# A change to a kernel

A Trainium2 kernel in raw Bass. Each change is traced through the code before it is run; then its result is given, and at the end why.

## The inputs

From the reference program:

~~~python
kernel_name = 'mk_adaln_attn_ffn_d1_seqx_r8_8e0554'
~~~

The reference program's inputs, by name, type and shape:

~~~text
x: float32 [32, 32, 512]
cond_128: float32 [32, 128]
fside_S_0: float32 [32]
L0_cond_W0: float32 [128, 128]
L0_cond_b0: float32 [128]
L0_cond_W1: float32 [128, 128]
L0_cond_b1: float32 [128]
L0_cond_W2: float32 [128, 8]
L0_cond_b2: float32 [8]
L0_cond_weight: float32 [8, 32, 32, 1]
L0_cond_bias_k: float32 [8, 32]
L0_attn_w1: float32 [512, 512]
L0_attn_w2: float32 [512, 512]
L0_attn_b2: float32 [512]
L0_attn_sparse_mask: float32 [512, 512]
L0_cond2_weight: float32 [32, 8, 9]
L0_cond2_c_weight: float32 [32, 128]
L0_ffn_W_org: float32 [512, 512]
L0_ffn_lora_down: float32 [8, 512, 64]
L0_ffn_lora_up: float32 [8, 64, 512]
L0_ffn_lora_keys: float32 [8, 128]
L0_ffn_Wq: float32 [128, 512]
~~~

## The kernel

This version passes the check below. Parts that the changes do not touch are left out, as marked.

~~~python
from contextlib import ExitStack
import concourse.bass as bass
from concourse import mybir
ALU = mybir.AluOpType
ACT = mybir.ActivationFunctionType
AX = mybir.AxisListType
F32 = mybir.dt.float32
F32R = mybir.dt.float32r
P = 128
B, C, L = 32, 32, 512
NT = B * C // P
BT = P // C
Q = L // P
KC, TAPS, GROUPS, PAD = 8, 9, 4, 4
E, R = 8, 64
RC = R // Q
HID = 128
PG = C // GROUPS
RP = P // PG
M = L // RP
EDGE = TAPS - 1 - PAD
TG = 2
NG = NT // TG
NH = NT // 2
BG = TG * BT
NTG = TG * P
ROUTER_SCALE = 1.0 / (C * float(P) ** 0.5)
_PACK = [("emb_t", B), ("w0", HID), ("b0", 1), ("w1", HID), ("b1", 1), ("w2", KC), ("b2", KC),
         ("keys_t", E), ("ctx_w_t", C), ("ctx_bias", GROUPS), ("bias_k", C)]
_CONST = [("eye", B), ("batch_rows", P), ("batch_tile", NT), ("own_block", BT)]
def columns(parts):
    at, out = 0, {}
    for name, n in parts:
        out[name] = (at, at + n)
        at += n
    return out, at
PACK, PACK_N = columns(_PACK)
CONST, CONST_N = columns(_CONST)
def adaln_attn_ffn(nc, x, small, const, kernels_k, attn_w1, attn_w2t, mask, attn_b2, wq, conv_w, edge_w,
                   ffn_w, lora_down, lora_up, out):
    with ExitStack() as ctx:
        def sb(name, shape, dt=F32):
            return ctx.enter_context(nc.sbuf_tensor(name, shape, dt))
        def sem(name):
            return ctx.enter_context(nc.semaphore(name))
# ... lines 46 to 49 left out
        kernels_sb = sb("kernels_sb", [P, C, KC])
        wq_sb = sb("wq_sb", [P, L])
        conv_raw = sb("conv_raw", [P, 2, L])
# ... lines 53 to 66 left out
        x1 = sb("x1", [P, NT, L])
# ... lines 68 to 78 left out
        mix = sb("mix", [P, NT, C, BT])
        mix_rows = sb("mix_rows", [P, NT, C])
        mix_bias = sb("mix_bias", [P, NT, P])
        ctx_w_rep = sb("ctx_w_rep", [P, GROUPS, RP, PG])
        ctx_sb = sb("ctx_sb", [P, GROUPS, B])
        att_rows = sb("att_rows", [P, NT, KC])
# ... lines 85 to 94 left out
        att_t = sb("att_t", [KC, B])
# ... lines 96 to 103 left out
        mix_prod = y_gelu[:, :, :].rearrange("p a b -> p (a b)").rearrange("p (t o k) -> p t o k", t=NT, k=KC)
        down_raw, ffn_raw, up_raw = w1_raw, w2_raw, w1_raw
        z32 = mask_sb[:, 0:2, :].rearrange("p a b -> p (a b)").rearrange("p (q n) -> p q n", q=Q)
        h32 = mask_sb[:, 2:4, :].rearrange("p a b -> p (a b)").rearrange("p (q n) -> p q n", q=Q)
        def operand(t):
            return t[:, 0:2, :].rearrange("p a b -> p (a b)").rearrange("p (q n) -> p q n", q=Q)
# ... lines 110 to 112 left out
        ER = EDGE * PG
        def edge_view(row, first):
            return edge[row:row + ER].rearrange("p u (c m) -> p (u c) m", m=M)[:, :, first:first + M - 1]
        def main_view(t, row, first):
            return t[row:row + ER].rearrange("p u (c m) -> p (u c) m", m=M)[:, :, first:first + M - 1]
        spilled = nc.dram_tensor("spilled", (NT, RP, P, M), F32, kind="Internal").ap()
        def half(v):
            return slice(v * L // 2, (v + 1) * L // 2)
        def part(name, rows=P):
            a, b = PACK[name]
            return small_sb[0:rows, a:b]
        def cpart(name, rows=P):
            a, b = CONST[name]
            return const_sb[0:rows, a:b]
        bank = [ctx.enter_context(nc.psum_tensor(f"bank{i}", [P, L], F32)) for i in range(8)]
# ... lines 128 to 130 left out
        last_ps = (bank[1], bank[2])
        cond_ps, h_ps = bank[4:6], bank[4:6]
        ctx_ps = bank[4][:, 0:GROUPS * B]
        bias_ps = bank[6:8]
        mlp_ps = router_ps = bank[6]
        h1_ps, h2_ps, logits_ps = mlp_ps[:, 0:B], mlp_ps[:, B:2 * B], mlp_ps[0:B, 2 * B:2 * B + KC]
        att_t_ps, att_rows_ps = mlp_ps[0:KC, 96:96 + B], mlp_ps[:, 128:128 + NT * KC]
        keys_ps, coef_ps = bank[7][:, 0:Q * E], bank[7][:, 0:BG]
        small_in, const_in, kernels_in, wq_in = sem("small_in"), sem("const_in"), sem("kernels_in"), sem("wq_in")
        conv_in, b2_in, mask_in, x1_in = sem("conv_in"), sem("b2_in"), sem("mask_in"), sem("x1_in")
        conv_w_ok = sem("conv_w_ok")
        w1_in = [sem(f"w1_in{d}") for d in range(Q)]
        w2_in = [sem(f"w2_in{d}") for d in range(Q)]
        down_in, ffn_in, up_in = sem("down_in"), sem("ffn_in"), sem("up_in")
        x_slot_in = [sem(f"x_slot_in{u}") for u in range(2)]
        w1_hi_ok, w1_lo_ok = sem("w1_hi_ok"), sem("w1_lo_ok")
        w2_hi_ok, w2_lo_ok = sem("w2_hi_ok"), sem("w2_lo_ok")
        ones_ok, zeros_ok = sem("ones_ok"), sem("zeros_ok")
        mlp_mm = sem("mlp_mm")
        gelus = sem("gelus")
        soft = sem("soft")
        att_exp_ok, att_mm = sem("att_exp_ok"), sem("att_mm")
        bias_terms, bias_mm, ctx_terms, ctx_mm = sem("bias_terms"), sem("bias_mm"), sem("ctx_terms"), sem("ctx_mm")
        ctx_ok, bias_ok, keys_mm, keys_ok, mix_ok = sem("ctx_ok"), sem("bias_ok"), sem("keys_mm"), sem("keys_ok"), sem("mix_ok")
        mix_step, mix_sums = sem("mix_step"), sem("mix_sums")
        s_mm, s_hi_ok, s_lo_ok = sem("s_mm"), sem("s_hi_ok"), sem("s_lo_ok")
# ... lines 157 to 170 left out
        def _(sp):
            sp.dma_start(small_sb[:, :], small).then_inc(small_in, 16)
            for d in range(Q):
                sp.dma_start(w1_raw[:, d, :], attn_w1[d]).then_inc(w1_in[d], 16)
                sp.dma_start(w2_raw[:, d, :], attn_w2t[d]).then_inc(w2_in[d], 16)
                if d == 1:
                    sp.dma_start(const_sb[:, :], const).then_inc(const_in, 16)
                    sp.dma_start(kernels_sb[:, :, :], kernels_k).then_inc(kernels_in, 16)
            sp.dma_start(mask_sb[:, :, :], mask).then_inc(mask_in, 16)
            for u in range(2):
                sp.dma_start(x_slot[:, u, :], x[u]).then_inc(x_slot_in[u], 16)
            sp.dma_start(b2_sb[:, :], attn_b2).then_inc(b2_in, 16)
            sp.dma_start(wq_sb[:, :], wq).then_inc(wq_in, 16)
            sp.dma_start(x1[:, :, :], x.rearrange("t p l -> p t l")).then_inc(x1_in, 16)
            sp.dma_start(conv_raw[:, 0, :], conv_w).then_inc(conv_in, 16)
            sp.dma_start(conv_raw[:, 1, :], edge_w).then_inc(conv_in, 16)
            def load_slot(t, u):
                sp.wait_ge(cond_mm, t - 1)
                sp.dma_start(x_slot[:, u, :], x[bass.ds(t, 1)].rearrange("t p l -> (t p) l")).then_inc(x_slot_in[u], 16)
            def spill(t):
                sp.wait_ge(mix_then_x1, t + 2)
                sp.dma_start(spilled[bass.ds(t, 1)].rearrange("t r p m -> p (t r) m"),
                             x1[:, bass.ds(t, 1), :].rearrange("p t (r m) -> p (t r) m", r=RP)).then_inc(spill_ok, 16)
            def regroup(g):
                sp.wait_ge(spill_ok, g * TG * 16 + TG * 16)
                for u in range(TG):
                    t = g * TG + u
                    sp.dma_start(main32[:, u, :], spilled[bass.ds(t, 1)].rearrange("t r (i c) m -> (t r i) (c m)", i=PG)
                                 ).then_inc(main_in, 16)
            def store(t):
                sp.wait_ge(out_ok, t + 1)
                sp.dma_start(out[bass.ds(t, 1)].rearrange("t p l -> (t p) l"), x1[:, bass.ds(t, 1), :].rearrange("p t l -> p (t l)")).then_inc(out_stored, 16)
            load_slot(2, 0)
            load_slot(3, 1)
            for t in range(3):
                load_slot(t + 4, t % 2)
                spill(t)
                if t == 1:
                    sp.wait_ge(s_hi_ok, Q)
                    sp.wait_ge(s_lo_ok, Q)
                    regroup(0)
            load_slot(NT - 1, 1)
            spill(3)
            sp.wait_ge(prep_hi, 3)
# ... lines 215 to 226 left out
            for v in range(2):
                sp.wait_ge(out_ok, NT + v)
                sp.dma_start(out[NT - 1, :, half(v)], x1[:, NT - 1, half(v)]).then_inc(out_stored, 16)
            sp.wait_ge(out_stored, 16 * (NT + 1))
        @block.gpsimd
        def _(pool):
            nc.gpsimd.memset(ones[:, :], 1.0).then_inc(ones_ok, 1)
            for d in range(Q):
                pool.wait_ge(w2_hi_ok, d + 1)
                nc.gpsimd.tensor_tensor(w2_lo[:, d, :], w2_raw[:, d, :], w2_hi[:, d, :].bitcast(F32), ALU.subtract).then_inc(w2_lo_ok, 1)
            def lo_parts(raw, hi, lo, hi_ok, done):
                for d in range(Q):
                    pool.wait_ge(hi_ok, d + 1)
                    nc.gpsimd.tensor_tensor(lo[:, d, :], raw[:, d, :], hi[:, d, :].bitcast(F32), ALU.subtract).then_inc(done, 1)
            pool.wait_ge(mix_step, 1)
            pool.wait_ge(kernels_in, 16)
            pool.wait_ge(const_in, 16)
            nc.gpsimd.tensor_tensor(mix_prod[:, NH:NT], att_rows[:, NH:NT, :].unsqueeze(2).broadcast_to([P, NH, C, KC]),
                                    kernels_sb[:, :, :].unsqueeze(1).broadcast_to([P, NH, C, KC]),
                                    ALU.mult).then_inc(mix_sums, 1)
            n, left = 1, KC // 2
            while left:
                pool.wait_ge(mix_sums, n)
                sums = mix_prod[:, NH:NT, :, 0:left] if left > 1 else mix_rows[:, NH:NT, :].unsqueeze(3)
                nc.gpsimd.tensor_tensor(sums, mix_prod[:, NH:NT, :, 0:left], mix_prod[:, NH:NT, :, left:2 * left],
                                        ALU.add).then_inc(mix_sums, 1)
                n, left = n + 1, left // 2
            pool.wait_ge(mix_sums, n)
            nc.gpsimd.tensor_tensor(mix[:, NH:NT], mix_rows[:, NH:NT, :].unsqueeze(3).broadcast_to([P, NH, C, BT]),
                                    cpart("own_block").unsqueeze(1).unsqueeze(1).broadcast_to([P, NH, C, BT]),
                                    ALU.mult).then_inc(mix_then_x1, 1)
            pool.wait_ge(w1_hi_ok, Q)
            pool.wait_ge(w1_lo_ok, Q)
            pool.dma_start(down_raw[:, :, :], lora_down).then_inc(down_in, 16)
            pool.wait_ge(w2_hi_ok, Q)
            pool.wait_ge(w2_lo_ok, Q)
            pool.dma_start(ffn_raw[:, :, :], ffn_w).then_inc(ffn_in, 16)
            pool.wait_ge(conv_in, 32)
            nc.gpsimd.tensor_copy(conv_hi[:, 0, :], conv_raw[:, 0, :]).then_inc(split_hi, 1)
            nc.gpsimd.tensor_copy(conv_hi[:, 1, :], conv_raw[:, 1, :]).then_inc(split_hi, 1)
            pool.wait_ge(split_hi, 2)
            nc.gpsimd.tensor_tensor(conv_lo[:, 0, :], conv_raw[:, 0, :], conv_hi[:, 0, :].bitcast(F32), ALU.subtract).then_inc(conv_w_ok, 1)
            nc.gpsimd.tensor_tensor(conv_lo[0:2 * ER, 1, :], conv_raw[0:2 * ER, 1, :], conv_hi[0:2 * ER, 1, :].bitcast(F32),
                                    ALU.subtract).then_inc(conv_w_ok, 1)
            pool.wait_ge(s_mm, Q)
            nc.gpsimd.memset(edge.bitcast(F32), 0.0).then_inc(zeros_ok, 1)
            lo_parts(down_raw, down_hi, down_lo, down_hi_ok, down_ok)
            pool.wait_ge(down_ok, Q)
            pool.dma_start(up_raw[:, :, :], lora_up).then_inc(up_in, 16)
            lo_parts(ffn_raw, ffn_hi, ffn_lo, ffn_hi_ok, ffn_ok)
            lo_parts(up_raw, up_hi, up_lo, up_hi_ok, up_ok)
        @block.scalar
        def _(act):
            def load_table(func, n):
                nc.scalar.activation(table_dummy[:, n:n + 1], ones[0:1, 0:1], func)
            act.wait_ge(ones_ok, 1)
            load_table(ACT.Gelu, 0)
            def w1_part(d):
                act.wait_ge(w1_in[d], 16)
                nc.scalar.copy(w1_hi[:, d, :], w1_raw[:, d, :]).then_inc(w1_hi_ok, 1)
            act.wait_ge(small_in, 16)
            act.wait_ge(mlp_mm, 1)
            nc.scalar.activation(h1[:, :], h1_ps, ACT.Gelu, bias=part("b0")).then_inc(gelus, 1)
            w1_part(0)
            act.wait_ge(mlp_mm, 2)
            nc.scalar.activation(h2[:, :], h2_ps, ACT.Gelu, bias=part("b1")).then_inc(gelus, 1)
            w1_part(1)
            load_table(ACT.Exp, 1)
            w1_part(2)
            act.wait_ge(soft, 3)
            nc.scalar.activation(att_exp[:, :], logits[:, :], ACT.Exp, accum_out=att_sum[:, :]).then_inc(att_exp_ok, 1)
            w1_part(3)
            load_table(ACT.Gelu, 2)
            def hi_of_s(q):
                act.wait_ge(s_then_y, q + 1)
                nc.scalar.copy(s_hi[:, q, :], s32[:, q % 2, :]).then_inc(s_hi_ok, 1)
            def hi_of_cond(t, u, slot_used):
                act.wait_ge(cond_biased, t + 1)
                if slot_used:
                    act.wait_ge(y_mm, t - 1)
                nc.scalar.copy(cond_hi_sb[:, u], cond32[:, u]).then_inc(cond_hi, 1)
            def gelu(t, u, used):
                act.wait_ge(s_then_y, t + Q + 1)
                act.wait_ge(mix_then_x1, used)
                nc.scalar.activation(gelu_sb[:, u, :], y32[:, u, :], ACT.Gelu).then_inc(gelus, 1)
            hi_of_s(0)
            hi_of_s(1)
            hi_of_cond(0, 0, False)
            hi_of_cond(1, 1, False)
            hi_of_s(2)
            hi_of_s(3)
            gelu(0, 0, 1)
            with act.Fori(0, NT // 2 - 2) as q:
                for k, u in ((q * 2 + 1, 1), (q * 2 + 2, 0)):
                    hi_of_cond(k + 1, 1 - u, True)
                    act.wait_ge(down_in, 16)
                    nc.scalar.copy(down_hi[:, bass.ds(k - 1, 1), :], down_raw[:, bass.ds(k - 1, 1), :]).then_inc(down_hi_ok, 1)
                    gelu(k, u, k)
            def main_hi_part(g, slot_used):
                act.wait_ge(main_in, g * TG * 16 + TG * 16)
                if slot_used:
                    act.wait_ge(conv_mm, g * 2)
                nc.scalar.copy(main_hi, main32[:, :, :]).then_inc(prep_hi, 1)
            def edge_hi_parts():
                nc.scalar.copy(edge_view(0, 1), main_view(main32, P - ER, 0)).then_inc(prep_hi, 1)
                nc.scalar.copy(edge_view(ER, 0), main_view(main32, 0, 1)).then_inc(prep_hi, 1)
            def hi_of_z(g, slot_used):
                act.wait_ge(zt_ok, g * TG + TG)
                if slot_used:
                    act.wait_ge(base_mm, g)
                nc.scalar.copy(z_hi_sb, z32).then_inc(z_hi, 1)
            def router_exps(g):
                act.wait_ge(router_step, g * 3 + 2)
                nc.scalar.activation(router_exp[:, :], router_ps[0:BG, 0:E], ACT.Exp, bias=router_bias[:, :],
                                     scale=ROUTER_SCALE, accum_out=router_sum[:, :]).then_inc(router_exp_ok, 1)
            def hi_of_h(g, slot_used):
                if slot_used:
                    act.wait_ge(out_mm, g * TG)
                for v in range(2):
                    act.wait_ge(h_ok, g * 2 + v + 1)
                    nc.scalar.copy(h_hi_sb[:, 2 * v:2 * v + 2], h32[:, 2 * v:2 * v + 2]).then_inc(h_hi, 1)
            def hi_parts(raw, hi, there, done):
                act.wait_ge(there, 16)
                for d in range(Q):
                    nc.scalar.copy(hi[:, d, :], raw[:, d, :]).then_inc(done, 1)
            k = NT - 3
            main_hi_part(0, False)
            hi_of_cond(k + 1, 0, True)
            act.wait_ge(zeros_ok, 1)
            edge_hi_parts()
            gelu(k, 1, k)
            hi_of_cond(k + 2, 1, True)
            gelu(k + 1, 0, k + 1)
            hi_parts(ffn_raw, ffn_hi, ffn_in, ffn_hi_ok)
            hi_of_z(0, False)
            gelu(NT - 1, 1, NT - 1)
            router_exps(0)
            hi_parts(up_raw, up_hi, up_in, up_hi_ok)
            main_hi_part(1, True)
            edge_hi_parts()
            hi_of_h(0, False)
            with act.Fori(1, NG - 1) as g:
                hi_of_z(g, True)
                router_exps(g)
                main_hi_part(g + 1, True)
# ... lines 372 to 377 left out
        def _(dve):
            def w_parts(d):
                dve.wait_ge(w2_in[d], 16)
                nc.vector.tensor_copy(w2_hi[:, d, :], w2_raw[:, d, :]).then_inc(w2_hi_ok, 1)
                dve.wait_ge(w1_hi_ok, d + 1)
                nc.vector.tensor_tensor(w1_lo[:, d, :], w1_raw[:, d, :], w1_hi[:, d, :].bitcast(F32),
                                        ALU.subtract).then_inc(w1_lo_ok, 1)
            dve.wait_ge(small_in, 16)
            nc.vector.tensor_copy(ctx_w_rep[:, :, :, :],
# ... lines 387 to 390 left out
            dve.wait_ge(mlp_mm, 3)
            nc.vector.tensor_tensor(logits[:, :], logits_ps, part("b2", B), ALU.add).then_inc(soft, 1)
            dve.wait_ge(soft, 1)
            nc.vector.tensor_reduce(att_max[:, :], logits[:, :], AX.X, ALU.max).then_inc(soft, 1)
            dve.wait_ge(soft, 2)
            nc.vector.tensor_scalar(logits[:, :], logits[:, :], att_max[:, 0:1], None, ALU.subtract).then_inc(soft, 1)
            w_parts(2)
            dve.wait_ge(att_exp_ok, 1)
            nc.vector.reciprocal(att_inv[:, :], att_sum[:, :]).then_inc(soft, 1)
            dve.wait_ge(soft, 4)
            nc.vector.tensor_scalar(att[:, :], att_exp[:, :], att_inv[:, 0:1], None, ALU.mult).then_inc(soft, 1)
            dve.wait_ge(soft, 5)
            dve.wait_ge(const_in, 16)
            nc.vector.tensor_tensor(att_tiles[:, :, :], att[:, :].unsqueeze(1).broadcast_to([B, NT, KC]),
                                    cpart("batch_tile", B).unsqueeze(2).broadcast_to([B, NT, KC]),
                                    ALU.mult).then_inc(soft, 1)
            w_parts(3)
            dve.wait_ge(ctx_mm, 1)
            nc.vector.tensor_tensor(ctx_sb[:, :, :], ctx_ps.rearrange("p (g b) -> p g b", g=GROUPS),
                                    part("ctx_bias").unsqueeze(2).broadcast_to([P, GROUPS, B]), ALU.add).then_inc(ctx_ok, 1)
            dve.wait_ge(att_mm, 1)
            nc.vector.tensor_copy(att_t[:, :], att_t_ps).then_inc(soft, 1)
            dve.wait_ge(soft, 7)
            nc.vector.tensor_tensor(mix_bias[0:KC].rearrange("k t (o b) -> k t o b", b=BT),
                                    att_t[:, :].rearrange("k (t b) -> k t b", b=BT).unsqueeze(2).broadcast_to([KC, NT, C, BT]),
                                    part("bias_k", KC).unsqueeze(1).unsqueeze(3).broadcast_to([KC, NT, C, BT]),
                                    ALU.mult).then_inc(bias_terms, 1)
            nc.vector.tensor_copy(att_rows[:, :, :], att_rows_ps.rearrange("p (t k) -> p t k", t=NT)).then_inc(mix_step, 1)
            dve.wait_ge(mix_step, 1)
            dve.wait_ge(kernels_in, 16)
            nc.vector.tensor_tensor(mix_prod[:, 0:NH], att_rows[:, 0:NH, :].unsqueeze(2).broadcast_to([P, NH, C, KC]),
                                    kernels_sb[:, :, :].unsqueeze(1).broadcast_to([P, NH, C, KC]),
                                    ALU.mult).then_inc(mix_step, 1)
            dve.wait_ge(mix_step, 2)
            nc.vector.tensor_reduce(mix_rows[:, 0:NH, :], mix_prod[:, 0:NH], AX.X, ALU.add).then_inc(mix_step, 1)
            dve.wait_ge(mix_step, 3)
            nc.vector.tensor_tensor(mix[:, 0:NH], mix_rows[:, 0:NH, :].unsqueeze(3).broadcast_to([P, NH, C, BT]),
                                    cpart("own_block").unsqueeze(1).unsqueeze(1).broadcast_to([P, NH, C, BT]),
                                    ALU.mult).then_inc(mix_ok, 1)
            def bias_cond(t, u, slot_used):
                dve.wait_ge(cond_mm, t + 1)
                if slot_used:
                    dve.wait_ge(cond_hi, t - 1)
                bias = mix_bias[:, bass.ds(t, 1), :].broadcast_to([P, Q, P])
                nc.vector.tensor_tensor(cond32[:, u], cond_ps[u][:, :].rearrange("p (q n) -> p q n", q=Q),
                                        bias, ALU.add).then_inc(cond_biased, 1)
            def lo_of_cond(t, u, slot_used):
                dve.wait_ge(cond_hi, t + 1)
                if slot_used:
                    dve.wait_ge(y_mm, t - 1)
                nc.vector.tensor_tensor(cond_lo_sb[:, u], cond32[:, u], cond_hi_sb[:, u].bitcast(F32),
                                        ALU.subtract).then_inc(cond_lo, 1)
            def bias_y(t, u):
                dve.wait_ge(y_mm, t + 1)
                dve.wait_ge(gelus, t + 1)
                nc.vector.tensor_tensor(y32[:, u, :], y_ps[u][:, :], b2_sb[:, :], ALU.add).then_inc(s_then_y, 1)
            def residual(t, u):
                dve.wait_ge(gelus, t + 3)
                row = x1[:, bass.ds(t, 1), :].rearrange("p t l -> p (t l)")
                nc.vector.tensor_tensor(row, row, gelu_sb[:, u, :], ALU.add).then_inc(mix_then_x1, 1)
            def mask_chunk(q):
                dve.wait_ge(s_mm, q + 1)
                if q >= 2:
                    dve.wait_ge(s_hi_ok, q - 1)
                nc.vector.tensor_tensor(s32[:, q % 2, :], s_ps[q][:, :], mask_sb[:, q, :], ALU.mult).then_inc(s_then_y, 1)
            def lo_of_s(q):
                dve.wait_ge(s_hi_ok, q + 1)
                nc.vector.tensor_tensor(s_lo[:, q, :], s32[:, q % 2, :], s_hi[:, q, :].bitcast(F32),
                                        ALU.subtract).then_inc(s_lo_ok, 1)
            dve.wait_ge(mask_in, 16)
            mask_chunk(0)
            dve.wait_ge(bias_mm, 1)
            for v in range(2):
                nc.vector.tensor_copy(mix_bias[:, v * NT // 2:(v + 1) * NT // 2, :],
                                      bias_ps[v][:, :].rearrange("p (t n) -> p t n", n=P)).then_inc(bias_ok, 1)
            lo_of_s(0)
            mask_chunk(1)
            dve.wait_ge(bias_ok, 2)
            bias_cond(0, 0, False)
            lo_of_s(1)
            bias_cond(1, 1, False)
            lo_of_cond(0, 0, False)
            mask_chunk(2)
            lo_of_cond(1, 1, False)
            mask_chunk(3)
            lo_of_s(2)
            lo_of_s(3)
            dve.wait_ge(keys_mm, 1)
            nc.vector.tensor_copy(folded_keys[:, :, :], keys_ps.rearrange("p (q e) -> p q e", q=Q)).then_inc(keys_ok, 1)
            dve.wait_ge(b2_in, 16)
            dve.wait_ge(x1_in, 16)
            dve.wait_ge(mix_ok, 1)
            dve.wait_ge(mix_then_x1, 1)
            bias_y(0, 0)
            def step(k, u):
                bias_cond(k + 1, 1 - u, True)
                residual(k - 1, 1 - u)
                lo_of_cond(k + 1, 1 - u, True)
                bias_y(k, u)
            def main_lo_part(g, slot_used):
                dve.wait_ge(prep_hi, g * 3 + 1)
                if slot_used:
                    dve.wait_ge(conv_mm, g * 2)
                nc.vector.tensor_tensor(main_lo, main32[:, :, :], main_hi.bitcast(F32), ALU.subtract).then_inc(prep_lo, 1)
            def edge_lo_parts(g):
                dve.wait_ge(prep_lo, g * 3 + 1)
                nc.vector.tensor_copy(edge_view(2 * ER, 1), main_view(main_lo, P - ER, 0).bitcast(F32)).then_inc(prep_lo, 1)
                nc.vector.tensor_copy(edge_view(3 * ER, 0), main_view(main_lo, 0, 1).bitcast(F32)).then_inc(prep_lo, 1)
# ... lines 499 to 501 left out
            def z_parts(g, slot_used):
                for v in range(2):
                    dve.wait_ge(conv_mm, g * 2 + v + 1)
                    own = slice(2 * v, 2 * v + 2)
                    nc.vector.tensor_tensor(z_nat[:, own], z_ps[v][:, :].rearrange("p (g b m) -> p g b m", g=2, m=M),
                                            ctx_sb[:, own, bass.ds(g * BG, BG)].unsqueeze(3).broadcast_to([P, 2, BG, M]),
                                            ALU.add).then_inc(z_ok, 1)
                dve.wait_ge(z_ok, g * 2 + 2)
                if slot_used:
                    dve.wait_ge(z_hi, g)
                for u in range(TG):
                    nc.vector.transpose(z32[:, :, u * P:(u + 1) * P].rearrange("p q (o c) -> p c q o", o=PG),
                                        z_nat[:, :, u * BT:(u + 1) * BT, :]).then_inc(zt_ok, 1)
                dve.wait_ge(zt_ok, g * TG + TG)
                if slot_used:
                    dve.wait_ge(router_mm, g)
                nc.vector.tensor_reduce(zsum[:, :, :].rearrange("p q (u b) -> p (q u) b", u=TG),
                                        z32.rearrange("p q (u o b) -> p (q u) b o", u=TG, b=BT), AX.X, ALU.add).then_inc(zsum_ok, 1)
                dve.wait_ge(z_hi, g + 1)
                if slot_used:
                    dve.wait_ge(base_mm, g)
                nc.vector.tensor_tensor(z_lo_sb, z32, z_hi_sb.bitcast(F32), ALU.subtract).then_inc(z_lo, 1)
            def router(g):
                dve.wait_ge(router_mm, g + 1)
                nc.vector.tensor_reduce(router_max[:, :], router_ps[0:BG, 0:E], AX.X, ALU.max).then_inc(router_step, 1)
                dve.wait_ge(router_step, g * 3 + 1)
                nc.vector.tensor_scalar(router_bias[:, :], router_max[:, :], -ROUTER_SCALE, None, ALU.mult).then_inc(router_step, 1)
                dve.wait_ge(router_exp_ok, g + 1)
                nc.vector.reciprocal(router_inv[:, :], router_sum[:, :]).then_inc(router_step, 1)
                dve.wait_ge(router_step, g * 3 + 3)
                nc.vector.tensor_scalar(coef[:, :, :], router_exp[:, :].unsqueeze(2).broadcast_to([BG, E, RC]), router_inv[:, 0:1], None, ALU.mult).then_inc(coef_ok, 1)
                dve.wait_ge(coef_mm, g + 1)
                nc.vector.tensor_copy(coef_rows[:, :, :], coef_ps.unsqueeze(1).broadcast_to([P, 2, BG])).then_inc(coef_rows_ok, 1)
            def h_parts(g, slot_used):
                dve.wait_ge(coef_rows_ok, g + 1)
                for v in range(2):
                    dve.wait_ge(h_mm, g * 2 + v + 1)
                    if slot_used and v == 0:
                        dve.wait_ge(h_hi, g * 2)
                    nc.vector.tensor_tensor(h32[:, 2 * v:2 * v + 2].rearrange("p q (u o b) -> p (q u) o b", u=TG, b=BT),
                                            h_ps[v][:, :].rearrange("p (q o b) -> p q o b", o=C, b=BT),
                                            coef_rows[:, :, :].rearrange("p q (u b) -> p (q u) b", u=TG)
                                            .unsqueeze(2).broadcast_to([P, 2 * TG, C, BT]),
                                            ALU.mult).then_inc(h_ok, 1)
                for v in range(2):
                    dve.wait_ge(h_hi, g * 2 + v + 1)
                    if slot_used and v == 0:
                        dve.wait_ge(out_mm, g * TG)
                    nc.vector.tensor_tensor(h_lo_sb[:, 2 * v:2 * v + 2], h32[:, 2 * v:2 * v + 2],
                                            h_hi_sb[:, 2 * v:2 * v + 2].bitcast(F32), ALU.subtract).then_inc(h_lo, 1)
            def result(g):
                for u in range(TG):
                    dve.wait_ge(out_mm, g * TG + u + 1)
                    row = x1[:, bass.ds(g * TG + u, 1), :].rearrange("p t l -> p (t l)")
                    nc.vector.tensor_tensor(row, out_ps[u][:, :], row, ALU.add).then_inc(out_ok, 1)
            k = NT - 3
            bias_cond(k + 1, 0, True)
            main_lo_part(0, False)
            lo_of_cond(k + 1, 0, True)
            residual(k - 1, 0)
            bias_y(k, 1)
            dve.wait_ge(zeros_ok, 1)
            edge_lo_parts(0)
            bias_cond(k + 2, 1, True)
            residual(k, 1)
            lo_of_cond(k + 2, 1, True)
            bias_y(k + 1, 0)
            dve.wait_ge(ctx_ok, 1)
            dve.wait_ge(cond_lo, NT)
            z_parts(0, False)
            residual(k + 1, 0)
            bias_y(NT - 1, 1)
            residual(NT - 1, 1)
            router(0)
            main_lo_part(1, True)
            edge_lo_parts(1)
            h_parts(0, False)
            with dve.Fori(1, NG - 1) as g:
                z_parts(g, True)
                result(g - 1)
# ... lines 582 to 589 left out
            dve.wait_ge(out_mm, NT - 1)
            nc.vector.tensor_tensor(x1[:, NT - 2, :], out_ps[0][:, :], x1[:, NT - 2, :], ALU.add).then_inc(out_ok, 1)
            for v in range(2):
                dve.wait_ge(out_mm, NT + v)
                nc.vector.tensor_tensor(x1[:, NT - 1, half(v)], last_ps[v][:, half(v)],
                                        x1[:, NT - 1, half(v)], ALU.add).then_inc(out_ok, 1)
        @block.tensor
        def _(pe):
            def three(dst, lhs_hi, lhs_lo, rhs_hi, rhs_lo, first, last):
                pe.matmul(dst, lhs_hi, rhs_hi, start=first, stop=False)
                pe.matmul(dst, lhs_hi, rhs_lo, start=False, stop=False)
                return pe.matmul(dst, lhs_lo, rhs_hi, start=False, stop=last)
            def s_part(q, d):
                return three(s_ps[q][:, :], w1_hi[:, d, q * P:(q + 1) * P], w1_lo[:, d, q * P:(q + 1) * P],
                             w2_hi[:, d, :], w2_lo[:, d, :], d == 0, d == Q - 1)
            def s_wait(d):
                for s in (w1_hi_ok, w1_lo_ok, w2_hi_ok, w2_lo_ok):
                    pe.wait_ge(s, d + 1)
            def cond(t, u, bank_used):
                pe.wait_ge(x_slot_in[u], t * 8 - u * 8 + 16)
                if bank_used:
                    pe.wait_ge(cond_biased, t - 1)
                rhs = mix[:, bass.ds(t, 1)].rearrange("p t o b -> p (t o b)")
                for q in range(Q):
                    mm = pe.matmul(cond_ps[u][:, q * P:(q + 1) * P], x_slot[:, u, q * P:(q + 1) * P], rhs,
                                   start=True, stop=True)
                mm.then_inc(cond_mm, 1)
            def y(t, u, s_is_new=False):
                pe.wait_ge(cond_hi, t + 1)
                pe.wait_ge(cond_lo, t + 1)
                pe.wait_ge(s_then_y, t + Q - 1)
                for q in range(Q):
                    if s_is_new:
                        pe.wait_ge(s_hi_ok, q + 1)
                        pe.wait_ge(s_lo_ok, q + 1)
                    mm = three(y_ps[u][:, :], cond_hi_sb[:, u, q, :], cond_lo_sb[:, u, q, :], s_hi[:, q, :], s_lo[:, q, :],
                               q == 0, q == Q - 1)
                mm.then_inc(y_mm, 1)
            def keep_warm(n):
                for _ in range(n):
                    pe.matmul(s_ps[0][:, 0:P], ones[:, :], ones[:, :], start=True, stop=True)
            pe.wait_ge(ones_ok, 1)
            keep_warm(6)
            pe.wait_ge(small_in, 16)
            pe.matmul(h1_ps, part("w0"), part("emb_t"), start=True, stop=True).then_inc(mlp_mm, 1)
            keep_warm(2)
            pe.wait_ge(gelus, 1)
            pe.matmul(h2_ps, part("w1"), h1[:, :], start=True, stop=True).then_inc(mlp_mm, 1)
            def s_kind(lhs, rhs, q, first):
                pe.matmul(s_ps[q][:, :], lhs[:, 0, q * P:(q + 1) * P], rhs[:, 0, :], start=first, stop=False)
            pe.wait_ge(w1_hi_ok, 1)
            pe.wait_ge(w2_hi_ok, 1)
            for q in range(Q):
                s_kind(w1_hi, w2_hi, q, True)
                if q == 1:
                    pe.wait_ge(gelus, 2)
                    pe.matmul(logits_ps, h2[:, :], part("w2"), start=True, stop=True).then_inc(mlp_mm, 1)
            pe.wait_ge(w1_lo_ok, 1)
            for q in range(Q):
                s_kind(w1_lo, w2_hi, q, False)
            pe.wait_ge(w2_lo_ok, 1)
            for q in range(Q):
                s_kind(w1_hi, w2_lo, q, False)
            pe.wait_ge(ctx_terms, 1)
            for g in range(GROUPS):
                mm = pe.matmul(ctx_ps[:, g * B:(g + 1) * B], ctx_w_rep[:, g].rearrange("p r o -> p (r o)"), part("emb_t"),
                               start=True, stop=True)
            mm.then_inc(ctx_mm, 1)
            pe.wait_ge(soft, 6)
            pe.wait_ge(const_in, 16)
            pe.matmul(att_t_ps, att[:, :], cpart("eye", B), start=True, stop=True)
            pe.matmul(att_rows_ps, cpart("batch_rows", B), att_tiles[:, :, :].rearrange("b t k -> b (t k)"),
                      start=True, stop=True).then_inc(att_mm, 1)
            s_wait(1)
            for q in range(Q):
                s_part(q, 1)
            for q in range(Q):
# ... lines 667 to 670 left out
                mm.then_inc(s_mm, 1)
                if q == 0:
                    pe.wait_ge(bias_terms, 1)
                    pe.wait_ge(mix_step, 1)
                    for v in range(2):
                        mm = pe.matmul(bias_ps[v][:, :], ones[0:KC, :],
                                       mix_bias[0:KC, v * NT // 2:(v + 1) * NT // 2, :].rearrange("k t n -> k (t n)"),
                                       start=True, stop=True)
                    mm.then_inc(bias_mm, 1)
                if q == 1:
                    pe.wait_ge(mix_ok, 1)
                    pe.wait_ge(ctx_ok, 1)
                    cond(0, 0, False)
                    cond(1, 1, False)
            pe.wait_ge(wq_in, 16)
            pe.wait_ge(bias_ok, 2)
            for q in range(Q):
                mm = pe.matmul(keys_ps[:, q * E:(q + 1) * E], wq_sb[:, q * P:(q + 1) * P], part("keys_t"), start=True, stop=True)
            mm.then_inc(keys_mm, 1)
            y(0, 0, True)
            pe.wait_ge(mix_then_x1, 1)
            with pe.Fori(0, NT // 2 - 1) as p:
                for k, u in ((p * 2 + 1, 1), (p * 2 + 2, 0)):
                    cond(k + 1, 1 - u, True)
                    y(k, u)
            def conv(g, bank_used):
                pe.wait_ge(prep_hi, g * 3 + 3)
                pe.wait_ge(prep_lo, g * 3 + 3)
                for v in range(2):
                    if bank_used:
                        pe.wait_ge(z_ok, g * 2 - 1 + v)
                    for grp in (2 * v, 2 * v + 1):
                        cols = slice(grp * P, (grp + 1) * P)
                        dst = z_ps[v][:, (grp % 2) * NTG:(grp % 2 + 1) * NTG].rearrange("p (u n) -> p u n", u=TG)
                        main_w, edge_w_hi, edge_w_lo = conv_hi[:, 0, cols], conv_hi[:, 1, cols], conv_lo[0:2 * ER, 1, cols]
# ... lines 706 to 711 left out
            def router_scores(g):
                pe.wait_ge(zsum_ok, g + 1)
                for q in range(Q):
                    mm = pe.matmul(router_ps[0:BG, 0:E], zsum[:, q, :], folded_keys[:, q, :], start=q == 0, stop=q == Q - 1)
                mm.then_inc(router_mm, 1)
# ... lines 717 to 734 left out
            def coef_on_rows(g):
                pe.wait_ge(coef_ok, g + 1)
                mm = pe.matmul(coef_ps, coef[:, :, :].rearrange("b e r -> b (e r)"), cpart("eye", BG)[:, 0:BG], start=True, stop=True)
                mm.then_inc(coef_mm, 1)
            def base(g, bank_used, tiles=TG):
                for u in range(tiles):
                    if bank_used:
                        pe.wait_ge(out_ok, g * TG - TG + u + 1)
                    for q in range(Q):
                        rows = slice(u * P, (u + 1) * P)
                        mm = three(out_ps[u][:, :], z_hi_sb[:, q, rows], z_lo_sb[:, q, rows], ffn_hi[:, q, :], ffn_lo[:, q, :],
                                   q == 0, False)
                if tiles == TG:
                    mm.then_inc(base_mm, 1)
            def last_base():
                pe.wait_ge(z_ok, NG * 2)
                pe.wait_ge(out_ok, NT - TG)
                for v in range(2):
                    for q in range(Q):
                        three(last_ps[v][:, half(v)], z_hi_sb[:, q, P:2 * P], z_lo_sb[:, q, P:2 * P],
                              ffn_hi[:, q, half(v)], ffn_lo[:, q, half(v)], q == 0, False)
            def delta(g, tiles=TG):
                pe.wait_ge(h_hi, g * 2 + 2)
                pe.wait_ge(h_lo, g * 2 + 2)
                for u in range(tiles):
                    for c in range(Q):
                        rows = slice(u * P, (u + 1) * P)
                        mm = three(out_ps[u][:, :], h_hi_sb[:, c, rows], h_lo_sb[:, c, rows], up_hi[:, c, :], up_lo[:, c, :],
                                   False, c == Q - 1)
                    mm.then_inc(out_mm, 1)
            def last_delta():
                for v in range(2):
                    for c in range(Q):
                        mm = three(last_ps[v][:, half(v)], h_hi_sb[:, c, P:2 * P], h_lo_sb[:, c, P:2 * P],
                                   up_hi[:, c, half(v)], up_lo[:, c, half(v)], False, c == Q - 1)
                    mm.then_inc(out_mm, 1)
# ... lines 771 to 796 left out
def kernel(**inputs):
# ... lines 798 to 801 left out
    def phases(v):
        return np.ascontiguousarray(np.swapaxes(v.reshape(*v.shape[:-1], M, RP), -1, -2)).reshape(v.shape)
    def summed(v):
        w = v.reshape(*v.shape[:-1], M, RP // Q, Q)
        return np.ascontiguousarray(np.moveaxis(w, (-1, -2, -3), (-3, -2, -1))).reshape(v.shape)
    def tile_rows(v):
        w = v.reshape(NT, BT, GROUPS, PG, *v.shape[2:])
        return np.ascontiguousarray(np.moveaxis(w, (3, 2, 1), (1, 2, 3))).reshape(NT, P, *v.shape[2:])
    def channels(v, axis):
        w = v.reshape(*v.shape[:axis], GROUPS, PG, *v.shape[axis + 1:])
        return np.ascontiguousarray(np.swapaxes(w, axis, axis + 1)).reshape(v.shape)
    def chunks(v):
        return np.ascontiguousarray(v.reshape(Q, P, -1).transpose(1, 0, 2))
    def rows_of(v):
        full = np.zeros((P, v.shape[1]), v.dtype)
        full[:v.shape[0]] = v
        return full
    def repeat(v, rows=P):
        return np.repeat(v[None, :], rows, axis=0)
    f = np.float32
    small = {
        "emb_t": a["cond_128"].T, "w0": a["L0_cond_W0"], "b0": a["L0_cond_b0"][:, None], "w1": a["L0_cond_W1"],
        "b1": a["L0_cond_b1"][:, None], "w2": a["L0_cond_W2"], "b2": repeat(a["L0_cond_b2"]),
        "keys_t": a["L0_ffn_lora_keys"].T, "ctx_w_t": a["L0_cond2_c_weight"].T, "ctx_bias": np.tile(a["fside_S_0"].reshape(GROUPS, PG).T, (RP, 1)),
# ... lines 826 to 835 left out
    conv_w = np.zeros((RP, PG, GROUPS, RP, PG), taps.dtype)
# ... lines 837 to 851 left out
    ffn_w = phases(summed(a["L0_ffn_W_org"]).T.copy())
    def rank_rows(v):
        return np.ascontiguousarray(v.reshape(E, Q, RC, L).transpose(1, 0, 2, 3)).reshape(E * R, L)
# ... lines 855 to 873 left out
    args = [nc.dram_tensor(k, v.shape, mybir.dt.from_np(v.dtype), kind="ExternalInput").ap() for k, v in arrays.items()]
    out = nc.dram_tensor("out", (NT, P, L), F32, kind="ExternalOutput").ap()
# ... lines 876 to 880 left out
~~~

## The check

Each version is built for the chip and then run in the instruction-level simulator with its race detector on. The run must end, and the outputs must be finite and agree with the reference within bounds. A version can fail by a data race, a semaphore race, a deadlock, NaN or inf, wrong values, a read of memory that it has not written, or a refusal by the build. The simulator fills memory that was never written with NaN and refuses most reads of bytes that still belong to an earlier tile. The race detector takes semaphore waits and drains, with what follows from them, as order. Queue order serves between TensorE's matmuls and transposes, except in the row-tile case below; on another engine it does not order a compute instruction's write after an earlier compute instruction's read, whatever the distance. It also counts as data races, when nothing orders them, two engines on one PSUM bank and 32-partition quadrant, reads included; two matmuls from different row tiles of one tiling mode into one bank and quadrant; and two Pool instructions in which different Q7 cores both read or both write the same 16 partitions, the cores being counted from each operand's start partition. A wait on an engine's compute instruction covers its earlier compute instructions. Most reads of SBUF or PSUM bytes last written under another tensor's name are refused, padding included.

## Change 1, to the kernel above

~~~diff
--- before.py
+++ after.py
@@ -21,7 +21,7 @@
 EDGE = TAPS - 1 - PAD
 TG = 2
 NG = NT // TG
-NH = NT // 2
+NH = 2
 BG = TG * BT
 NTG = TG * P
 ROUTER_SCALE = 1.0 / (C * float(P) ** 0.5)
@@ -181,9 +181,6 @@
                 sp.dma_start(x_slot[:, u, :], x[u]).then_inc(x_slot_in[u], 16)
             sp.dma_start(b2_sb[:, :], attn_b2).then_inc(b2_in, 16)
             sp.dma_start(wq_sb[:, :], wq).then_inc(wq_in, 16)
-            sp.dma_start(x1[:, :, :], x.rearrange("t p l -> p t l")).then_inc(x1_in, 16)
-            sp.dma_start(conv_raw[:, 0, :], conv_w).then_inc(conv_in, 16)
-            sp.dma_start(conv_raw[:, 1, :], edge_w).then_inc(conv_in, 16)
             def load_slot(t, u):
                 sp.wait_ge(cond_mm, t - 1)
                 sp.dma_start(x_slot[:, u, :], x[bass.ds(t, 1)].rearrange("t p l -> (t p) l")).then_inc(x_slot_in[u], 16)
@@ -200,8 +197,19 @@
             def store(t):
                 sp.wait_ge(out_ok, t + 1)
                 sp.dma_start(out[bass.ds(t, 1)].rearrange("t p l -> (t p) l"), x1[:, bass.ds(t, 1), :].rearrange("p t l -> p (t l)")).then_inc(out_stored, 16)
+            def load_x1(first):
+                tiles = slice(first, first + NT // 2)
+                sp.dma_start(x1[:, tiles, :], x[tiles].rearrange("t p l -> p t l")).then_inc(x1_in, 16)
+            load_x1(0)
             load_slot(2, 0)
             load_slot(3, 1)
+            sp.dma_start(conv_raw[:, 0, :], conv_w).then_inc(conv_in, 16)
+            sp.dma_start(conv_raw[:, 1, :], edge_w).then_inc(conv_in, 16)
+            for s in (w1_hi_ok, w1_lo_ok, w2_hi_ok, w2_lo_ok):
+                sp.wait_ge(s, Q)
+            sp.dma_start(down_raw[:, :, :], lora_down).then_inc(down_in, 16)
+            load_x1(NT // 2)
+            sp.dma_start(ffn_raw[:, :, :], ffn_w).then_inc(ffn_in, 16)
             for t in range(3):
                 load_slot(t + 4, t % 2)
                 spill(t)
@@ -238,11 +246,16 @@
                 for d in range(Q):
                     pool.wait_ge(hi_ok, d + 1)
                     nc.gpsimd.tensor_tensor(lo[:, d, :], raw[:, d, :], hi[:, d, :].bitcast(F32), ALU.subtract).then_inc(done, 1)
+            pool.wait_ge(soft, 7)
+            nc.gpsimd.tensor_tensor(mix_bias[0:KC].rearrange("k t (o b) -> k t o b", b=BT),
+                                    att_t[:, :].rearrange("k (t b) -> k t b", b=BT).unsqueeze(2).broadcast_to([KC, NT, C, BT]),
+                                    part("bias_k", KC).unsqueeze(1).unsqueeze(3).broadcast_to([KC, NT, C, BT]),
+                                    ALU.mult).then_inc(bias_terms, 1)
             pool.wait_ge(mix_step, 1)
             pool.wait_ge(kernels_in, 16)
             pool.wait_ge(const_in, 16)
-            nc.gpsimd.tensor_tensor(mix_prod[:, NH:NT], att_rows[:, NH:NT, :].unsqueeze(2).broadcast_to([P, NH, C, KC]),
-                                    kernels_sb[:, :, :].unsqueeze(1).broadcast_to([P, NH, C, KC]),
+            nc.gpsimd.tensor_tensor(mix_prod[:, NH:NT], att_rows[:, NH:NT, :].unsqueeze(2).broadcast_to([P, NT - NH, C, KC]),
+                                    kernels_sb[:, :, :].unsqueeze(1).broadcast_to([P, NT - NH, C, KC]),
                                     ALU.mult).then_inc(mix_sums, 1)
             n, left = 1, KC // 2
             while left:
@@ -252,15 +265,9 @@
                                         ALU.add).then_inc(mix_sums, 1)
                 n, left = n + 1, left // 2
             pool.wait_ge(mix_sums, n)
-            nc.gpsimd.tensor_tensor(mix[:, NH:NT], mix_rows[:, NH:NT, :].unsqueeze(3).broadcast_to([P, NH, C, BT]),
-                                    cpart("own_block").unsqueeze(1).unsqueeze(1).broadcast_to([P, NH, C, BT]),
+            nc.gpsimd.tensor_tensor(mix[:, NH:NT], mix_rows[:, NH:NT, :].unsqueeze(3).broadcast_to([P, NT - NH, C, BT]),
+                                    cpart("own_block").unsqueeze(1).unsqueeze(1).broadcast_to([P, NT - NH, C, BT]),
                                     ALU.mult).then_inc(mix_then_x1, 1)
-            pool.wait_ge(w1_hi_ok, Q)
-            pool.wait_ge(w1_lo_ok, Q)
-            pool.dma_start(down_raw[:, :, :], lora_down).then_inc(down_in, 16)
-            pool.wait_ge(w2_hi_ok, Q)
-            pool.wait_ge(w2_lo_ok, Q)
-            pool.dma_start(ffn_raw[:, :, :], ffn_w).then_inc(ffn_in, 16)
             pool.wait_ge(conv_in, 32)
             nc.gpsimd.tensor_copy(conv_hi[:, 0, :], conv_raw[:, 0, :]).then_inc(split_hi, 1)
             nc.gpsimd.tensor_copy(conv_hi[:, 1, :], conv_raw[:, 1, :]).then_inc(split_hi, 1)
@@ -309,11 +316,15 @@
                 act.wait_ge(s_then_y, t + Q + 1)
                 act.wait_ge(mix_then_x1, used)
                 nc.scalar.activation(gelu_sb[:, u, :], y32[:, u, :], ACT.Gelu).then_inc(gelus, 1)
+            act.wait_ge(bias_mm, 1)
+            for v in range(2):
+                nc.scalar.copy(mix_bias[:, v * NT // 2:(v + 1) * NT // 2, :],
+                                      bias_ps[v][:, :].rearrange("p (t n) -> p t n", n=P)).then_inc(bias_ok, 1)
             hi_of_s(0)
+            hi_of_cond(0, 0, False)
             hi_of_s(1)
-            hi_of_cond(0, 0, False)
+            hi_of_s(2)
             hi_of_cond(1, 1, False)
-            hi_of_s(2)
             hi_of_s(3)
             gelu(0, 0, 1)
             with act.Fori(0, NT // 2 - 2) as q:
@@ -356,9 +367,9 @@
             edge_hi_parts()
             gelu(k, 1, k)
             hi_of_cond(k + 2, 1, True)
-            gelu(k + 1, 0, k + 1)
             hi_parts(ffn_raw, ffn_hi, ffn_in, ffn_hi_ok)
             hi_of_z(0, False)
+            gelu(k + 1, 0, k + 1)
             gelu(NT - 1, 1, NT - 1)
             router_exps(0)
             hi_parts(up_raw, up_hi, up_in, up_hi_ok)
@@ -410,11 +421,6 @@
                                     part("ctx_bias").unsqueeze(2).broadcast_to([P, GROUPS, B]), ALU.add).then_inc(ctx_ok, 1)
             dve.wait_ge(att_mm, 1)
             nc.vector.tensor_copy(att_t[:, :], att_t_ps).then_inc(soft, 1)
-            dve.wait_ge(soft, 7)
-            nc.vector.tensor_tensor(mix_bias[0:KC].rearrange("k t (o b) -> k t o b", b=BT),
-                                    att_t[:, :].rearrange("k (t b) -> k t b", b=BT).unsqueeze(2).broadcast_to([KC, NT, C, BT]),
-                                    part("bias_k", KC).unsqueeze(1).unsqueeze(3).broadcast_to([KC, NT, C, BT]),
-                                    ALU.mult).then_inc(bias_terms, 1)
             nc.vector.tensor_copy(att_rows[:, :, :], att_rows_ps.rearrange("p (t k) -> p t k", t=NT)).then_inc(mix_step, 1)
             dve.wait_ge(mix_step, 1)
             dve.wait_ge(kernels_in, 16)
@@ -459,21 +465,17 @@
                                         ALU.subtract).then_inc(s_lo_ok, 1)
             dve.wait_ge(mask_in, 16)
             mask_chunk(0)
-            dve.wait_ge(bias_mm, 1)
-            for v in range(2):
-                nc.vector.tensor_copy(mix_bias[:, v * NT // 2:(v + 1) * NT // 2, :],
-                                      bias_ps[v][:, :].rearrange("p (t n) -> p t n", n=P)).then_inc(bias_ok, 1)
             lo_of_s(0)
-            mask_chunk(1)
             dve.wait_ge(bias_ok, 2)
             bias_cond(0, 0, False)
+            mask_chunk(1)
+            lo_of_cond(0, 0, False)
             lo_of_s(1)
+            mask_chunk(2)
             bias_cond(1, 1, False)
-            lo_of_cond(0, 0, False)
-            mask_chunk(2)
+            lo_of_s(2)
+            mask_chunk(3)
             lo_of_cond(1, 1, False)
-            mask_chunk(3)
-            lo_of_s(2)
             lo_of_s(3)
             dve.wait_ge(keys_mm, 1)
             nc.vector.tensor_copy(folded_keys[:, :, :], keys_ps.rearrange("p (q e) -> p q e", q=Q)).then_inc(keys_ok, 1)
@@ -554,21 +556,22 @@
                     dve.wait_ge(out_mm, g * TG + u + 1)
                     row = x1[:, bass.ds(g * TG + u, 1), :].rearrange("p t l -> p (t l)")
                     nc.vector.tensor_tensor(row, out_ps[u][:, :], row, ALU.add).then_inc(out_ok, 1)
+            dve.wait_ge(x1_in, 32)
             k = NT - 3
             bias_cond(k + 1, 0, True)
+            residual(k - 1, 0)
+            lo_of_cond(k + 1, 0, True)
             main_lo_part(0, False)
-            lo_of_cond(k + 1, 0, True)
-            residual(k - 1, 0)
             bias_y(k, 1)
             dve.wait_ge(zeros_ok, 1)
             edge_lo_parts(0)
             bias_cond(k + 2, 1, True)
             residual(k, 1)
             lo_of_cond(k + 2, 1, True)
-            bias_y(k + 1, 0)
             dve.wait_ge(ctx_ok, 1)
             dve.wait_ge(cond_lo, NT)
             z_parts(0, False)
+            bias_y(k + 1, 0)
             residual(k + 1, 0)
             bias_y(NT - 1, 1)
             residual(NT - 1, 1)
@@ -629,7 +632,7 @@
                 for _ in range(n):
                     pe.matmul(s_ps[0][:, 0:P], ones[:, :], ones[:, :], start=True, stop=True)
             pe.wait_ge(ones_ok, 1)
-            keep_warm(6)
+            keep_warm(8)
             pe.wait_ge(small_in, 16)
             pe.matmul(h1_ps, part("w0"), part("emb_t"), start=True, stop=True).then_inc(mlp_mm, 1)
             keep_warm(2)
@@ -677,11 +680,10 @@
                                        mix_bias[0:KC, v * NT // 2:(v + 1) * NT // 2, :].rearrange("k t n -> k (t n)"),
                                        start=True, stop=True)
                     mm.then_inc(bias_mm, 1)
-                if q == 1:
                     pe.wait_ge(mix_ok, 1)
                     pe.wait_ge(ctx_ok, 1)
-                    cond(0, 0, False)
-                    cond(1, 1, False)
+                if 1 <= q <= 2:
+                    cond(q - 1, q - 1, False)
             pe.wait_ge(wq_in, 16)
             pe.wait_ge(bias_ok, 2)
             for q in range(Q):
~~~

### Trace

1. The diff, hunk by hunk.
 a. `NH = 2`: Vector builds tiles 0-1 of `mix`, Pool tiles 2-7.
 b. SP: the one whole `x1` load becomes `load_x1(0)` and `load_x1(NT // 2)`, each adding 16 to `x1_in`. The conv loads move later, and the `down_raw` and `ffn_raw` loads move here from Pool.
 c. Pool: gains the `mix_bias[0:KC]` product after `soft` 7, uses `NT - NH` shapes, loses two DMAs and four waits.
 d. ACT: copies `bias_ps` to `mix_bias`; the order of `hi_of_s`/`hi_of_cond` changes; `gelu(k + 1, ...)` moves behind `hi_of_z(0)`.
 e. Vector: loses both bias pieces; mask/cond order changes; adds `dve.wait_ge(x1_in, 32)`; `main_lo_part(0)` and `bias_y(k + 1, 0)` move later.
 f. PE: `keep_warm(8)`; `mix_ok`/`ctx_ok` waits at q=0; `cond(q - 1, q - 1, False)` at q=1 and 2.

2. NH: NT = 32*32/128 = 8. Vector writes `mix[:, 0:2]`, and `cond(0)` and `cond(1)` read just these after `mix_ok`. Pool's shapes are all 6 tiles. `cond(2)` lies in the PE loop behind `pe.wait_ge(mix_then_x1, 1)`, Pool's final increment. Do Pool operands cross cores? All start at partition 0, so core k keeps its own 16 partitions.

3. Pool's `mix_bias` product: who writes `att_t`? Vector, with its seventh `soft` increment; `pool.wait_ge(soft, 7)` sees it. `small_sb` was waited for by Vector before any of those increments, so the order follows. All operands are SBUF, legal on Pool.

4. ACT's bias copy: PE reads `mix_bias[0:KC]` and increments `bias_mm`; ACT waits for it before overwriting those rows. Does bank 7 collide with `keys_ps`? PE waits `bias_ok` 2 first. In bank 6 the Vector read of `att_rows_ps` precedes PE through `mix_step`. Vector's `bias_cond` retains its `bias_ok` 2 wait.

5. Mask order, by hand. `mask_chunk(2)` overwrites `s32[:,0]`, which `lo_of_s(0)` read on the same engine. Vector's `lo_of_s(1)` waits `s_hi_ok` 2; ACT's `hi_of_s(1)` waited `s_then_y` 2, which is `mask_chunk(1)`, behind `lo_of_s(0)`. Ordered. `mask_chunk(3)` overwrites slot 1: `lo_of_s(2)` waits `s_hi_ok` 3, hence `s_then_y` 3, hence `mask_chunk(2)`, behind `lo_of_s(1)`. Ordered too.

6. Can this start-up deadlock? PE q=0 needs `mix_ok` and `ctx_ok`, both issued by Vector before `mask_chunk(0)`. ACT runs hi_s0, hi_c0, hi_s1, hi_s2, hi_c1, hi_s3; Vector supplies mask 0, cond 0, mask 1, mask 2, cond 1, mask 3 in the same order, and each lo part asks only for what ACT has already been able to do. No cycle.

7. SP's weight loads: `down_raw` is `w1_raw`, read by ACT's copy and Vector's subtraction; `ffn_raw` is `w2_raw`, read by Vector's copy and Pool's subtraction. The loop `for s in (w1_hi_ok, w1_lo_ok, w2_hi_ok, w2_lo_ok): sp.wait_ge(s, Q)` covers all four.

8. The split `x1` load: does `dve.wait_ge(x1_in, 16)`, before `bias_y(0, 0)`, mean that tiles 0-3 have landed? Between the two loads SP waits `cond_mm` 1 and 2 and the four split semaphores at 4. None of these depends on `x1_in`. So the second load may be issued while the first is unfinished, and before Vector reaches its wait, which comes after all mask work.

9. Is the first load ahead because both are on SP's queue? The Trainium skill's DMA page says completion is not FIFO per issuing engine, and that two DMAs in flight on one semaphore can fill each other's count. With both spread over 16 engines, engine 0 may have posted 2 while engine 15 has posted 0, so 16 is reachable with part of tiles 0-3 missing. The wait at 16 can therefore be met by increments from either DMA.

10. What of the other shared counts? `conv_in` is waited at its total, 32. `x_slot_in[u]` is refilled only after `cond_mm` shows the slot consumed. `spill_ok` 32 is waited before `spill(2)`. `w1_in` has one semaphore per chunk. The only intermediate wait with a later, ungated DMA is `x1_in` at 16. The later `dve.wait_ge(x1_in, 32)` is the full total and sound by itself; residuals 0-3 run in the Vector loop under the weak wait, residual 4 follows the strong one.

11. Tail order. `z_parts(0)` ends on `z_hi` 1; ACT reaches `hi_of_z(0)` after `gelu(5)`, which needs `s_then_y` 10 (`bias_y(5)`) and `mix_then_x1` 5, both earlier on Vector, and after `hi_of_cond(7)`, which needs `bias_cond(7)`, also earlier. PE's `y(7)` would need `bias_y(5)`, present. No cycle shows. Whether `out_ps` or `z_hi_sb` shares memory with `y_ps` or `y32`, and what PE waits before `base(0)`, is in left-out lines; no finding rests on it.

12. `keep_warm(8)` only lengthens writes to `s_ps[0]` that later `start=True` matmuls replace on the same engine.

13. Weighing: the one printed fault is `x1_in`, where nothing orders the second load's increments behind the wait at 16. It holds on the code's ordering regardless of actual timing, and would be reported as a semaphore race; the unordered read of `x1` by `residual(0)` is the same fault's data side. Doubt remains as to how strictly two DMAs on one queue are treated. The forecast is a semaphore race on `x1_in`.

Verdict before the run: it fails with a semaphore race (chance of passing: 25 in 100).

### Result

The version failed with a semaphore race.

~~~text
SemaphoreRace: DVE (I-538) waits for semaphore $107 x1_in >= 16, which can be met by SP (I-68) (incremented it to 16) and also by SP (I-80) (incremented it to 32): on hardware the wait may pass after either.
~~~

## Trying a fix

Steps 8 and 9 found this fault: Vector's I-538 waits for x1_in ($107) at 16, and SP's I-68, `load_x1(0)`, or I-80, `load_x1(NT // 2)`, can supply that count. Each half needs its own semaphore; an SP wait between the loads would also stall later SP work.

~~~diff
--- before.py
+++ after.py
@@ -139,5 +139,5 @@
         small_in, const_in, kernels_in, wq_in = sem("small_in"), sem("const_in"), sem("kernels_in"), sem("wq_in")
         conv_in, b2_in, mask_in, x1_in = sem("conv_in"), sem("b2_in"), sem("mask_in"), sem("x1_in")
-        conv_w_ok = sem("conv_w_ok")
+        conv_w_ok, x1_rest_in = sem("conv_w_ok"), sem("x1_rest_in")
         w1_in = [sem(f"w1_in{d}") for d in range(Q)]
         w2_in = [sem(f"w2_in{d}") for d in range(Q)]
@@ -198,8 +198,8 @@
                 sp.wait_ge(out_ok, t + 1)
                 sp.dma_start(out[bass.ds(t, 1)].rearrange("t p l -> (t p) l"), x1[:, bass.ds(t, 1), :].rearrange("p t l -> p (t l)")).then_inc(out_stored, 16)
-            def load_x1(first):
+            def load_x1(first, there):
                 tiles = slice(first, first + NT // 2)
-                sp.dma_start(x1[:, tiles, :], x[tiles].rearrange("t p l -> p t l")).then_inc(x1_in, 16)
-            load_x1(0)
+                sp.dma_start(x1[:, tiles, :], x[tiles].rearrange("t p l -> p t l")).then_inc(there, 16)
+            load_x1(0, x1_in)
             load_slot(2, 0)
             load_slot(3, 1)
@@ -209,5 +209,5 @@
                 sp.wait_ge(s, Q)
             sp.dma_start(down_raw[:, :, :], lora_down).then_inc(down_in, 16)
-            load_x1(NT // 2)
+            load_x1(NT // 2, x1_rest_in)
             sp.dma_start(ffn_raw[:, :, :], ffn_w).then_inc(ffn_in, 16)
             for t in range(3):
@@ -557,5 +557,5 @@
                     row = x1[:, bass.ds(g * TG + u, 1), :].rearrange("p t l -> p (t l)")
                     nc.vector.tensor_tensor(row, out_ps[u][:, :], row, ALU.add).then_inc(out_ok, 1)
-            dve.wait_ge(x1_in, 32)
+            dve.wait_ge(x1_rest_in, 16)
             k = NT - 3
             bias_cond(k + 1, 0, True)
~~~

With one DMA per semaphore, 16 on `x1_in` means tiles 0-3 and 16 on `x1_rest_in` means tiles 4-7; residuals 0-3 follow the first wait, residual 4 the second. The new semaphore takes one more of the 256 on the core, of which some are reserved. The main risk is a fault hidden so far: `z_parts(0)` now precedes `bias_y(k + 1, 0)`, and what guards `out_ps` before `base(0)` is not printed. A pass is more likely than not. Chance of passing: 77 in 100.

The patched version passed the check.

The run confirms that a semaphore for each half of the `x1` load cures the fault; nothing was run on a chip. Both loads stay ungated by each other, and only one more semaphore is spent. The run passed with `z_parts(0)` before `bias_y(k + 1, 0)`, so the risk named for `out_ps` did not show. The forecast's placing of residuals 0-3 rests on a left-out loop.

## Why change 1 failed

The rule that decides the case is on the Trainium skill's DMA page: completion is not FIFO per issuing engine, and two DMAs in flight on one semaphore can fill each other's count. Before the change, one load made 16 the whole total.

The result on a chip can be wrong: that page reports stale partitions observed on trn2 with such sharing, and here the early `residual` calls likely read and rewrite tiles 0 to 3 under the weak wait.

The trace in hindsight. Steps 8 and 9 decided it, and both hold. Step 13's doubt about how strictly two DMAs on one queue are treated is settled for the checker: sharing the SP queue does not order their increments. Step 11 left the memory shared by `out_ps` and `z_hi_sb`, and the waits before `base(0)`, open in left-out lines; the patched version keeps that tail order and passed, so the check found nothing there. Step 10's placing of residuals 0 to 3 in the Vector loop rests on a left-out loop.

To carry over. When several DMAs increment the same semaphore, as after a load is split, check every wait below their total: unless a later DMA is issued only after that wait has been met, or after the increments that it counts, its own increments can satisfy it early, even from the same queue.
